# A change to a kernel

A Trainium2 kernel in raw Bass. Each change is traced through the code before it is run; then its result is given, and at the end why.

## The inputs

The reference program's inputs, by name, type and shape:

~~~text
x: float32 [32, 128, 512]
cond_1024: float32 [32, 512]
L0_cond_weight: float32 [512, 512]
L1_cond_Wx: float32 [512, 512]
L1_cond_Wh: float32 [512, 512]
L1_cond_b: float32 [512]
L2_cond_base_layer: float32 [512, 512]
L2_cond_w1: float32 [512, 512]
L2_cond_b1: float32 [512]
L2_cond_w2: float32 [512, 8192]
L2_cond_b2: float32 [8192]
L2_cond_ln_g: float32 [512]
L2_cond_ln_b: float32 [512]
L3_cond_Wx: float32 [512, 2048]
L3_cond_Wh: float32 [512, 2048]
L3_cond_b: float32 [2048]
~~~

## The kernel

This version passes the check below. Parts that the changes do not touch are left out, as marked.

~~~python
import concourse.bass as bass
from concourse import mybir
from contextlib import ExitStack
B, T, D, H, RANK = 32, 128, 512, 512, 8
P = 128
KC = D // P
STEPS = 4
TOK = STEPS * B
TILES = T // STEPS
GATES = 4
GW = GATES * P
RH = RANK // 2
RING = 4
TOP = 13
X1_SHIFT = 5
X2_SHIFT = 6
Z_SHIFT = 23
FIRST_MOVES = 16 * KC
MOVES = 16 * (STEPS - 1) * KC
LN_EPS = 1e-5
L0_EPS = 1e-8
def build(nc, xT, condT, cond, w0, wx1, wh1, b1T, base, hw1, hb1T, hw2, hb2, ln_g, ln_b, wx3, wh3, b3, out):
    fp32 = mybir.dt.float32
    f32r = mybir.dt.float32r
    fp16 = mybir.dt.float16
    i32 = mybir.dt.int32
    ALU = mybir.AluOpType
    ACT = mybir.ActivationFunctionType
    AX = mybir.AxisListType
    ctx = ExitStack()
    with ctx:
        def sb(name, shape, dt=fp32):
            return ctx.enter_context(nc.sbuf_tensor(name, shape, dt))
        def sem(name):
            return ctx.enter_context(nc.semaphore(name))
        def bank(name):
            return ctx.enter_context(nc.psum_tensor(name, [P, 512], fp32))
        def over(name, shape, dt, offset):
            return nc.alloc_sbuf_tensor_at(name, shape, dt, offset=offset)
        w0_hi, w0_lo = sb("w0_hi", [P, KC, D], fp16), sb("w0_lo", [P, KC, D], fp16)
        wx1_hi, wx1_lo = sb("wx1_hi", [P, KC, H], fp16), sb("wx1_lo", [P, KC, H], fp16)
        wh1_hi, wh1_lo = sb("wh1_hi", [P, KC, H], fp16), sb("wh1_lo", [P, KC, H], fp16)
        base_hi, base_lo = sb("base_hi", [P, KC, D], fp16), sb("base_lo", [P, KC, D], fp16)
        a_hi, a_lo = sb("a_hi", [P, KC, 2, P], fp16), sb("a_lo", [P, KC, 2, P], fp16)
        b_hi, b_lo = sb("b_hi", [P, 2, D], fp16), sb("b_lo", [P, 2, D], fp16)
        w0_sq = over("w0_sq", [P, KC, D], fp32, nc.sbuf_base)
        wh3_hi = sb("wh3_hi", [P, KC, KC * GW], fp16)
        wh3_lo = sb("wh3_lo", [P, KC, KC * GW], fp16)
        wh3_staged = over("wh3_staged", [P, KC, KC * GW], fp32, nc.sbuf_base)
        wx3_hi = sb("wx3_hi", [P, KC, KC * GW], f32r)
        ring = over("ring", [P, RING, KC, D], fp32, nc.sbuf_base)
# ... lines 52 to 55 left out
        b2_bc = b3_bc[:].rearrange("p (q n) -> p q n", q=4)
        w1_sb = b3_bc[:].rearrange("p (k n) -> p k n", k=KC)
        ident = sb("ident", [P, P])
        same_b = sb("same_b", [P, B])
        condT_sb = sb("condT_sb", [P, KC, B])
        ysT = sb("ysT", [P, KC, B])
        dT = sb("dT", [P, KC, B])
        rows_at = nc.sbuf_base
        rows = sb("rows", [P, 4, D])
        ln_rows = rows[0:B]
        ae = ln_rows[:, 0]
        a_rows, b_rows = rows[:, 0:2], rows[:, 2:4]
        stats, moments, ln_s = ln_rows[:, 3, 0:6], ln_rows[:, 3, 8:10], ln_rows[:, 3, 12:16]
        absmax = sb("absmax", [P, 11])
        absmax_all = sb("absmax_all", [P, 11])
        exps = sb("exps", [P, 9])
        scales = sb("scales", [P, 9])
        s_w0, s_wx1, s_wh1, s_a, s_wh3, s_h = (scales[:, n:n + 1] for n in (1, 2, 3, 5, 7, 8))
        unscales = sb("unscales", [P, 2])
        un_rnn, un_lstm = unscales[:, 0:1], unscales[:, 1:2]
        l2_scales = sb("l2_scales", [P, 4])
        s_base, s_b = l2_scales[:, 0:1], l2_scales[:, 1:2]
# ... lines 78 to 88 left out
        shared = sb("shared", [P, 3, KC * D])
        xw_step = [shared[:, q].rearrange("p (t n) -> p t n", t=STEPS) for q in range(2)]
        xw_tok = shared[:, 2].rearrange("p (j n) -> p j n", j=KC)
        W0_SLOT, WH1_SLOT, WX1_SLOT = 0, 1, 2
        WX3_SLOT = [0, 1, 2, 0]
        late = sb("late", [P, KC * D])
        x3T = [late[:, TOK * KC * q:TOK * KC * (q + 1)].rearrange("p (k t b) -> p k t b", k=KC, t=STEPS) for q in range(2)]
        x2_16 = late[:, 1024:1536].bitcast(fp16).rearrange("p (h k n) -> p h k n", h=2, k=KC)
        zm = late[:, 1536:1792].rearrange("p (h t b) -> p h t b", h=2, t=STEPS)
        zm16 = late[:, 1792:2048].bitcast(fp16).rearrange("p (h a n) -> p h a n", h=2, a=2)
        xT_sb = [sb(f"xT_sb{q}", [P, KC, STEPS, B]) for q in range(2)]
        x1T = [sb(f"x1T{q}", [P, KC, STEPS, B]) for q in range(2)]
        x2T = [sb("x2T0", [P, KC, STEPS, B]), over("x2T1", [P, KC, STEPS, B], fp32, rows_at)]
# ... lines 102 to 120 left out
        ps_z = bank("ps_z")
        ps_x3 = bank("ps_x3")
        ps_xw = [bank("ps_xw0"), bank("ps_xw1")]
        ps_gates = bank("ps_gates")
        ps_lstm_t = bank("ps_lstm_t")
        ps_rows = [ps_xw[0], ps_xw[1], ps_gates, ps_lstm_t]
        ld_cond = sem("ld_cond")
        ld_w0 = sem("ld_w0")
        ld_wh1 = sem("ld_wh1")
        ld_wx1 = sem("ld_wx1")
        ld_w1 = sem("ld_w1")
        ld_wh3 = [sem(f"ld_wh3_{k}") for k in range(KC)]
        ld_base = sem("ld_base")
        ld_b1 = sem("ld_b1")
        ld_b2 = sem("ld_b2")
# ... lines 136 to 143 left out
        consts_ready = sem("consts_ready")
# ... lines 145 to 157 left out
        absmax_ready = sem("absmax_ready")
        absmax_spread = sem("absmax_spread")
        scales_ready = sem("scales_ready")
        h0_hi, h0_lo = sem("h0_hi"), sem("h0_lo")
        w_hi_ready = sem("w_hi_ready")
        w_lo_ready = sem("w_lo_ready")
        wh3_hi_ready, wh3_lo_ready = sem("wh3_hi_ready"), sem("wh3_lo_ready")
        l2_hi_ready, l2_lo_ready = sem("l2_hi_ready"), sem("l2_lo_ready")
        wx3_hi_ready = sem("wx3_hi_ready")
        wx3_lo_ready = [sem(f"wx3_lo_ready{k}") for k in range(KC)]
        w2_used = sem("w2_used")
        rows_ready = sem("rows_ready")
        a_ps = sem("a_ps")
        m_ready = sem("m_ready")
        m_spread = sem("m_spread")
# ... lines 173 to 210 left out
        lstm_hi_ready = sem("lstm_hi_ready")
        lstm_lo_ready = sem("lstm_lo_ready")
        out_ready = sem("out_ready")
        block = ctx.enter_context(nc.Block())
        TILE_S_LINKS = 5
        def stages(i):
            return [0 <= i + k < TILES for k in (1, 0, -1, -2, 2)]
        HEAD = [-1, 0, 1]
        TAIL = [30, 31, 32, 33]
        def pipeline(engine, iteration, prepare=None, second_setup=None):
            def ahead(i):
                if prepare and i <= TAIL[-1]:
                    prepare(i // 2, i % 2, stages(i), i)
            ahead(HEAD[0])
            for i in HEAD:
                iteration(i // 2, i % 2, stages(i), i)
                if i == 0 and second_setup:
                    second_setup()
                ahead(i + 1)
            with engine.Fori(1, 15) as m:
                for p in range(2):
                    iteration(m, p, [True] * 5, None)
                    if prepare:
                        prepare(m + p, (p + 1) % 2, [True] * 5, None)
            for i in TAIL:
                iteration(i // 2, i % 2, stages(i), i)
                ahead(i + 1)
        def tile_no(m, p, lag):
            return 2 * m + (p - lag)
        def step_no(m, p, lag, s):
            return 8 * m + (4 * (p - lag) + s)
        def turn(m, p, lag):
            return m + (p - lag) // 2
        def wait(engine, sem_, value):
            if not isinstance(value, int) or value > 0:
                engine.wait_ge(sem_, value)
        @block.sync
        def _(sp):
            by_chunk = "(k p) n -> p k n"
            sp.dma_start(condT_sb[:], condT).then_inc(ld_cond, 16)
            sp.dma_start(ln_rows[:, 0], cond).then_inc(ld_cond, 16)
            sp.dma_start(ln_rows[:, 1], ln_g.partition_broadcast(B)).then_inc(ld_cond, 16)
            sp.dma_start(ln_rows[:, 2], ln_b.partition_broadcast(B)).then_inc(ld_cond, 16)
            sp.dma_start(hb1T_sb[:], hb1T).then_inc(ld_cond, 16)
            def load_weight(w, slot, landed):
                sp.dma_start(shared[:, slot].rearrange("p (k n) -> p k n", k=KC), w.rearrange(by_chunk, p=P))\
                  .then_inc(landed, 16)
            load_weight(w0, W0_SLOT, ld_w0)
            sp.dma_start(w1_sb, hw1.rearrange(by_chunk, p=P)).then_inc(ld_w1, 16)
            sp.dma_start(xT_sb[0][:], xT[0]).then_inc(ld_x[0], 16)
            load_weight(wx1, WX1_SLOT, ld_wx1)
            load_weight(wh1, WH1_SLOT, ld_wh1)
            sp.dma_start(xT_sb[1][:], xT[1]).then_inc(ld_x[1], 16)
            sp.dma_start(b1T_sb[:], b1T).then_inc(ld_b1, 16)
            def load_w2(n):
                sp.dma_start(ring[:, n % RING], hw2[n // RANK, n % RANK].rearrange(by_chunk, p=P))\
                  .then_inc(ld_ring[n % RING], 16)
            for n in range(RING):
                load_w2(n)
            sp.wait_ge(u_ps, 1)
            for q in range(4):
                for j in range(RH):
                    sp.dma_start(b2_bc[B * j:B * j + B, q], hb2[q // 2, RH * (q % 2) + j].partition_broadcast(B))\
                      .then_inc(ld_b2, 16)
            for n in range(RING, 2 * RANK):
                sp.wait_ge(w2_used, n - RING + 1)
                load_w2(n)
            sp.dma_start(late[:].rearrange("p (k n) -> p k n", k=KC), base.rearrange(by_chunk, p=P)).then_inc(ld_base, 16)
            for k in range(KC):
                sp.dma_start(wh3_staged[:, k], wh3[P * k:P * k + P]).then_inc(ld_wh3[k], 16)
            for k in range(KC):
                if k < 3:
                    sp.wait_ge(w_lo_ready, 3)
                else:
                    sp.wait_ge(wx3_lo_ready[0], 1)
                sp.dma_start(shared[:, WX3_SLOT[k]], wx3[P * k:P * k + P]).then_inc(ld_wx3[k], 16)
            sp.wait_ge(rows_ready, 4)
            sp.dma_start(b3_bc[:], b3.partition_broadcast(P)).then_inc(ld_b3, 16)
            def iteration(m, p, has, i):
                q1 = (p + 1) % 2
                if has[2]:
                    for j in range(KC):
                        wait(sp, xw_ready, step_no(m, p, 1, j + 1))
                        for s in range(STEPS):
                            sp.dma_start(xw_step[q1][B * j:B * j + B, s], xw_tok[B * s:B * s + B, j])\
                              .then_inc(xw_moved_first[q1] if s == 0 else xw_moved[q1], 16)
                if has[3]:
                    wait(sp, out_ready, step_no(m, p, 2, STEPS))
                    sp.dma_start(out[tile_no(m, p, 2)], x3T[p]).then_inc(st_out[p], 16)
            pipeline(sp, iteration)
            for q in range(2):
                sp.wait_ge(st_out[q], 16 * TILES // 2)
        @block.gpsimd
        def _(pool):
            MAX = bass.bass_isa.ReduceOp.max
            def wx3_low(k):
                pool.wait_ge(ld_wx3[k], 16)
                pool.wait_ge(wx3_hi_ready, k + 1)
                pool.wait_ge(w2_used, 2 * RANK)
                nc.gpsimd.tensor_tensor(wx3_lo[:, k], shared[:, WX3_SLOT[k]], wx3_hi[:, k].bitcast(fp32), ALU.subtract)\
                  .then_inc(wx3_lo_ready[k], 1)
            nc.gpsimd.memset(ident[:], 0.0).then_inc(consts_cleared, 1)
            nc.gpsimd.memset(same_b[:], 0.0).then_inc(consts_cleared, 1)
            nc.gpsimd.memset(cell[:], 0.0).then_inc(consts_ready, 1)
            pool.wait_ge(consts_cleared, 2)
            nc.gpsimd.affine_select(out=ident[:], in_=ident[:], compare_op=ALU.not_equal, fill=1.0, base=0,
                                    pattern=[[-1, P]], channel_multiplier=1).then_inc(consts_ready, 1)
            for g in range(RH):
                nc.gpsimd.affine_select(out=same_b[:], in_=same_b[:], compare_op=ALU.not_equal, fill=1.0,
                                        base=-B * g, pattern=[[-1, B]], channel_multiplier=1)\
                  .then_inc(consts_ready, 1)
                pool.wait_ge(consts_ready, 3 + g)
            def spread(n, columns):
                pool.wait_ge(absmax_ready, n + 1)
                nc.gpsimd.partition_all_reduce(absmax_all[:, columns], absmax[:, columns], P, MAX)\
                  .then_inc(absmax_spread, 1)
            def spread_x():
                nc.gpsimd.partition_all_reduce(m_all[:], m_part[:], P, MAX).then_inc(m_spread, 1)
            spread(0, slice(0, 4))
            pool.wait_ge(m_ready, 1)
            spread_x()
            def second_setup():
                spread(1, slice(4, 7))
                spread(2, slice(7, 11))
            def prepare(m, p, has, i):
                q1 = (p + 1) % 2
                if has[0]:
                    a = tile_no(m, p, -1)
                    wait(pool, ld_x[q1], 16 * (turn(m, p, -1) + 1))
                    wait(pool, ys_ready, 1 if i == -1 else 0)
                    wait(pool, x2_ready, step_no(m, p, 0, 0))
                    nc.gpsimd.tensor_tensor(x1T[q1][:], xT_sb[q1][:], ysT[:].unsqueeze(2).broadcast_to([P, KC, STEPS, B]),
                                            ALU.mult).then_inc(xs_ready, 1)
# ... lines 344 to 360 left out
        def _(act):
            def high(out_, in_, scale):
                return nc.scalar.activation(out_, in_, ACT.Copy, scale=scale)
            def wx3_high(k):
                act.wait_ge(ld_wx3[k], 16)
                nc.scalar.copy(wx3_hi[:, k], shared[:, WX3_SLOT[k]]).then_inc(wx3_hi_ready, 1)
            def weight_high(w_hi, slot, s_w):
                high(w_hi[:].rearrange("p k n -> p (k n)"), shared[:, slot], s_w).then_inc(w_hi_ready, 1)
            act.wait_ge(ln_var_ready, 1)
            nc.scalar.activation(ln_s[:, 1:2], ln_s[:, 0:1], ACT.Sqrt).then_inc(ln_root_ready, 1)
            act.wait_ge(u_ready, 1)
            nc.scalar.activation(hyperT, hyperT, ACT.Gelu).then_inc(hyper_ready, 1)
            act.wait_ge(d_var_ready, 1)
            nc.scalar.activation(root_d, var_d, ACT.Sqrt).then_inc(d_root_ready, 1)
            act.wait_ge(scales_ready, 1)
            weight_high(w0_hi, W0_SLOT, s_w0)
            high(rnn_h16[:, :, 0], condT_sb[:], s_h).then_inc(h0_hi, 1)
            high(lstm_h16[:, 0], condT_sb[:], s_h).then_inc(h0_hi, 1)
            def second_setup():
                act.wait_ge(scales_ready, 2)
                for half in range(2):
                    act.wait_ge(a_ps, half + 1)
                    src = ps_x3 if half == 0 else ps_z
                    high(a_hi[:, :, half], src[:].rearrange("p (k n) -> p k n", k=KC), s_a).then_inc(l2_hi_ready, 1)
                high(b_hi[:], b_rows, s_b).then_inc(l2_hi_ready, 1)
                high(base_hi[:].rearrange("p k n -> p (k n)"), late[:], s_base).then_inc(l2_hi_ready, 1)
                act.wait_ge(scales_ready, 3)
                for k in range(KC):
                    high(wh3_hi[:, k], wh3_staged[:, k], s_wh3).then_inc(wh3_hi_ready, 1)
                act.wait_ge(wh3_lo_ready, KC)
                for k in range(KC - 1):
                    wx3_high(k)
                act.wait_ge(l2_lo_ready, 4)
            def prepare(m, p, has, i):
                q1 = (p + 1) % 2
                if has[2]:
                    wait(act, x2_s_ready, tile_no(m, p, 1) + 1)
                    wait(act, x2_ready, step_no(m, p, 1, STEPS))
                    high(x2_16[:, 0], x2T[q1][:].rearrange("p k t b -> p k (t b)"), x2_s[:, 0:1]).then_inc(x2_hi_ready, 1)
                if has[0]:
                    a = tile_no(m, p, -1)
                    wait(act, tile_s_ready, a + 1)
                    wait(act, xs_ready, a + 1)
                    high(xs16[:, 0], x1T[q1][:].rearrange("p k t b -> p k (t b)"), tile_s[q1][:, 0:1])\
                        .then_inc(xs_hi_ready, 1)
# ... lines 406 to 446 left out
        def _(dve):
            links = [0]
            def link(ins):
                links[0] += 1
                ins.then_inc(dve_set, 1)
                dve.wait_ge(dve_set, links[0])
            def exponents(out_, in_):
                return nc.vector.tensor_scalar(out_.bitcast(i32), in_.bitcast(i32), 0x7F800000, None, ALU.bitwise_and)
            def over_power(out_, in_, top):
                return nc.vector.tensor_scalar(out_.bitcast(i32), in_.bitcast(i32), -1.0, float((127 + 127 + top) << 23),
                                               ALU.mult, ALU.add)
            def low(out_, in_, scale, hi):
                return nc.vector.scalar_tensor_tensor(out_, in_, scale, hi, ALU.mult, ALU.subtract)
            def magnitude(column, x):
                return nc.vector.tensor_reduce(absmax[:, column:column + 1], x, AX.X, ALU.max, apply_absolute_value=True)
# ... lines 462 to 513 left out
            nc.vector.tensor_tensor(dT[:], newton_d, root_d, ALU.mult)
            dve.wait_ge(scales_ready, 1)
            nc.vector.tensor_scalar(m_shift[:, 0:1], scales[:, 0:1], 2.0 ** -(TOP - 3), None, ALU.mult)
            nc.vector.tensor_copy(tile_w[:, 0:1], s_w0)
# ... lines 518 to 520 left out
            def weight_low(n, w_lo, w_hi, slot, s_w):
                dve.wait_ge(w_hi_ready, n + 1)
                low(w_lo[:].rearrange("p k n -> p (k n)"), shared[:, slot], s_w, w_hi[:].rearrange("p k n -> p (k n)"))\
                    .then_inc(w_lo_ready, 1)
            weight_low(0, w0_lo, w0_hi, W0_SLOT, s_w0)
            dve.wait_ge(ld_b1, 16)
            dve.wait_ge(consts_ready, 2 + RH)
            def wx3_low(k):
                dve.wait_ge(wx3_hi_ready, k + 1)
                dve.wait_ge(w2_used, 2 * RANK)
                nc.vector.tensor_tensor(wx3_lo[:, k], shared[:, WX3_SLOT[k]], wx3_hi[:, k].bitcast(fp32), ALU.subtract)\
                  .then_inc(wx3_lo_ready[k], 1)
            def second_setup():
                def low_rank(q):
                    dve.wait_ge(w2_used, RH * (q + 1))
                    nc.vector.tensor_tensor(rows[:, q], ps_rows[q][:], b2_bc[:, q], ALU.add).then_inc(rows_ready, 1)
                dve.wait_ge(ld_b2, 16 * 4 * RH)
                low_rank(0)
                low_rank(1)
                dve.wait_ge(rows_ready, 2)
                magnitude(5, a_rows.rearrange("p h n -> p (h n)"))
                dve.wait_ge(ld_base, 16)
                magnitude(4, late[:])
                low_rank(2)
                low_rank(3)
                dve.wait_ge(rows_ready, 4)
                magnitude(6, b_rows.rearrange("p h n -> p (h n)")).then_inc(absmax_ready, 1)
                def wh3_magnitude(k):
                    dve.wait_ge(ld_wh3[k], 16)
                    return magnitude(7 + k, wh3_staged[:, k])
                wh3_magnitude(0)
                dve.wait_ge(absmax_spread, 2)
                link(nc.vector.tensor_scalar(exps[:, 4:7], absmax_all[:, 4:7], 2.0 ** -60, None, ALU.max))
                link(exponents(exps[:, 4:7], exps[:, 4:7]))
                link(over_power(scales[:, 4:7], exps[:, 4:7], TOP))
                link(nc.vector.tensor_scalar(l2_scales[:, 2:3], s_a, 2.0 ** -Z_SHIFT, None, ALU.mult))
                link(nc.vector.tensor_tensor(l2_scales[:, 3:4], l2_scales[:, 2:3], scales[:, 6:7], ALU.mult))
                link(nc.vector.tensor_tensor(s_base, l2_scales[:, 3:4], scales[:, 4:5], ALU.min))
                link(over_power(l2_scales[:, 2:3], l2_scales[:, 2:3], 0))
                nc.vector.tensor_tensor(s_b, l2_scales[:, 2:3], s_base, ALU.mult).then_inc(scales_ready, 1)
                wh3_magnitude(1)
                wh3_magnitude(2)
                wh3_magnitude(3).then_inc(absmax_ready, 1)
                for half in range(2):
                    dve.wait_ge(l2_hi_ready, half + 1)
                    src = ps_x3 if half == 0 else ps_z
                    low(a_lo[:, :, half], src[:].rearrange("p (k n) -> p k n", k=KC), s_a, a_hi[:, :, half])\
                        .then_inc(l2_lo_ready, 1)
                dve.wait_ge(l2_hi_ready, 3)
                low(b_lo[:], b_rows, s_b, b_hi[:]).then_inc(l2_lo_ready, 1)
                dve.wait_ge(absmax_spread, 3)
                link(nc.vector.tensor_reduce(exps[:, 7:8], absmax_all[:, 7:11], AX.X, ALU.max))
                link(nc.vector.tensor_scalar(exps[:, 7:8], exps[:, 7:8], 2.0 ** -60, None, ALU.max))
                link(exponents(exps[:, 7:8], exps[:, 7:8]))
                over_power(s_wh3, exps[:, 7:8], TOP).then_inc(scales_ready, 1)
                dve.wait_ge(l2_hi_ready, 4)
                low(base_lo[:].rearrange("p k n -> p (k n)"), late[:], s_base, base_hi[:].rearrange("p k n -> p (k n)"))\
                    .then_inc(l2_lo_ready, 1)
                dve.wait_ge(scales_ready, 3)
                link(nc.vector.tensor_tensor(unscales[:, 1:2], s_wh3, s_h, ALU.mult))
                link(over_power(unscales[:, 1:2], unscales[:, 1:2], 0))
                for k in range(KC):
                    dve.wait_ge(wh3_hi_ready, k + 1)
                    low(wh3_lo[:, k], wh3_staged[:, k], s_wh3, wh3_hi[:, k]).then_inc(wh3_lo_ready, 1)
            def prepare(m, p, has, i):
                q1 = (p + 1) % 2
                if has[2]:
                    a = tile_no(m, p, 1)
                    nc.vector.tensor_copy(x2_s[:, 0:1], tile_s[q1][:, 2:3])
                    nc.vector.tensor_tensor(x2_s[:, 1:2], tile_s[q1][:, 2:3], s_base, ALU.mult).then_inc(x2_s_chain, 1)
                    wait(dve, x2_s_chain, a + 1)
                    over_power(x2_s[:, 1:2], x2_s[:, 1:2], 0).then_inc(x2_s_ready, 1)
                if has[0]:
                    a = tile_no(m, p, -1)
                    wait(dve, m_spread, a + 1)
                    nc.vector.tensor_tensor(m_exp[:], m_all[:].broadcast_to([P, 3]), m_least[:], ALU.max)\
                      .then_inc(tile_s_chain, 1)
                    wait(dve, tile_s_chain, TILE_S_LINKS * a + 1)
                    exponents(m_exp[:], m_exp[:]).then_inc(tile_s_chain, 1)
                    wait(dve, tile_s_chain, TILE_S_LINKS * a + 2)
                    over_power(m_scale[:], m_exp[:], TOP).then_inc(tile_s_chain, 1)
                    wait(dve, tile_s_chain, TILE_S_LINKS * a + 3)
                    nc.vector.tensor_tensor(tile_s[q1][:, 0:3], m_scale[:], m_shift[:], ALU.mult).then_inc(tile_s_ready, 1)
                    wait(dve, tile_s_ready, a + 1)
                    nc.vector.tensor_tensor(tile_p[:], tile_s[q1][:, 0:2], tile_w[:], ALU.mult).then_inc(tile_s_chain, 1)
                    wait(dve, tile_s_chain, TILE_S_LINKS * a + 4)
                    over_power(tile_s[q1][:, 3:5], tile_p[:], 0).then_inc(tile_s_chain, 1)
                    wait(dve, tile_s_chain, TILE_S_LINKS * a + 5)
                    nc.vector.tensor_scalar(d_un[:], dT[:], tile_s[q1][:, 3:4], None, ALU.mult)
                if has[2]:
                    wait(dve, x2_hi_ready, tile_no(m, p, 1) + 1)
                    low(x2_16[:, 1], x2T[q1][:].rearrange("p k t b -> p k (t b)"), x2_s[:, 0:1], x2_16[:, 0])\
                        .then_inc(x2_lo_ready, 1)
                if has[0]:
                    wait(dve, xs_hi_ready, tile_no(m, p, -1) + 1)
                    low(xs16[:, 1], x1T[q1][:].rearrange("p k t b -> p k (t b)"), tile_s[q1][:, 0:1], xs16[:, 0])\
                        .then_inc(xs_lo_ready, 1)
            def iteration(m, p, has, i):
                q1 = (p + 1) % 2
                def xw_evac(j):
                    a = tile_no(m, p, 1)
                    wait(dve, xw_ps, step_no(m, p, 1, j + 1))
                    nc.vector.tensor_tensor(xw_tok[:, j], ps_xw[j % 2][:], b3_bc[:, GW * j:GW * j + GW], ALU.add)\
                      .then_inc(xw_ready, 1)
                if i == 1:
                    wx3_low(0)
                if i == -1:
                    weight_low(1, wx1_lo, wx1_hi, WX1_SLOT, s_wx1)
                    weight_low(2, wh1_lo, wh1_hi, WH1_SLOT, s_wh1)
                    dve.wait_ge(h0_hi, 2)
                    low(rnn_h16[:, :, 1], condT_sb[:], s_h, rnn_h16[:, :, 0]).then_inc(h0_lo, 1)
                    low(lstm_h16[:, 1], condT_sb[:], s_h, lstm_h16[:, 0]).then_inc(h0_lo, 1)
                for s in range(STEPS):
                    t, r = step_no(m, p, 2, s), step_no(m, p, 0, s)
# ... lines 635 to 678 left out
                    if has[0] and s == 0:
# ... lines 680 to 684 left out
                        wait(dve, l0_scaled, a + 1)
                        nc.vector.tensor_tensor(x1T[q1][:], x1T[q1][:], xT_sb[q1][:], ALU.add).then_inc(x1_ready, 1)
                    if has[2] and s == 0:
                        a = tile_no(m, p, 1)
                        wait(dve, z_ready, a + 1)
                        nc.vector.tensor_tensor(zm[:].rearrange("p h t b -> p (h t) b"),
                                                ps_z[:, 0:2 * P].rearrange("p (n b) -> p n b", b=B),
                                                same_b[:].unsqueeze(1).broadcast_to([P, 2 * STEPS, B]), ALU.mult)\
                          .then_inc(zm_ready, 1)
                        wait(dve, zm_hi_ready, a + 1)
                        low(zm16[:, 1], zm.rearrange("p h t b -> p h (t b)"), 2.0 ** -Z_SHIFT, zm16[:, 0])\
# ... lines 696 to 728 left out
            pipeline(dve, iteration, prepare, second_setup)
        @block.tensor
        def _(pe):
            pe.wait_ge(consts_ready, 2 + RH)
            pe.wait_ge(ae_ready, 1)
            for k in range(KC):
                last = nc.tensor.transpose(ps_z[:, B * k:B * k + B], ae[:, P * k:P * k + P], ident[0:B, 0:B])
            last.then_inc(aeT_ps, 1)
            pe.wait_ge(ld_w1, 16)
            pe.wait_ge(aeT_ready, 1)
            for oc in range(KC):
                for k in range(KC):
                    last = nc.tensor.matmul(ps_x3[:, B * oc:B * oc + B], w1_sb[:, k, P * oc:P * oc + P], aeT[:, k],
                                            start=(k == 0), stop=(k == KC - 1))
            last.then_inc(u_ps, 1)
            pe.wait_ge(ys_ready, 2)
            for oc in range(KC):
                for k in range(KC):
                    last = nc.tensor.matmul(ps_z[:, B * oc:B * oc + B], w0_sq[:, k, P * oc:P * oc + P], ysq[:, k],
                                            start=(k == 0), stop=(k == KC - 1))
            last.then_inc(dsum_ready, 1)
            pe.wait_ge(hyper_ready, 1)
            def w2_piece(n):
                q, j = n // RH, n % RH
                pe.wait_ge(ld_ring[n % RING], 16 * (n // RING + 1))
                for k in range(KC):
                    last = nc.tensor.matmul(ps_rows[q][B * j:B * j + B, :], hyperT[:, k], ring[:, n % RING, k],
                                            start=(k == 0), stop=(k == KC - 1), tile_position=(0, B * j))
                last.then_inc(w2_used, 1)
            w2_piece(0)
            w2_piece(1)
            W2_BETWEEN = {(-1, 0): (2, 3, 4), (-1, 1): (5, 6), (-1, 2): (7, 8),
                          (0, 0): (9, 10), (0, 1): (11, 12), (0, 2): (13, 14), (0, 3): (15,)}
            def second_setup():
                pe.wait_ge(rows_ready, 2)
                for half in range(2):
                    dst = ps_x3 if half == 0 else ps_z
                    for k in range(KC):
                        last = nc.tensor.transpose(dst[:, P * k:P * k + P], a_rows[:, half, P * k:P * k + P], ident[:])
                    last.then_inc(a_ps, 1)
                pe.wait_ge(l2_lo_ready, 4)
            def split_product(psum, w_parts, x_parts, first=True, final=True):
                (w_hi, w_lo), (x_hi, x_lo) = w_parts, x_parts
                triples = [(w, x) for ws, xs_ in ((w_hi, x_hi), (w_hi, x_lo), (w_lo, x_hi)) for w, x in zip(ws, xs_)]
                for n, (w, x) in enumerate(triples):
                    last = nc.tensor.matmul(psum, w, x, start=(first and n == 0), stop=(final and n == len(triples) - 1))
                return last
            def chunks(w, at):
                return [w[:, k, at:at + P] for k in range(KC)]
            def dense(psum, w_hi, w_lo, x16, outs, **flags):
                for oc in outs:
                    last = split_product(psum[:, TOK * oc:TOK * oc + TOK], (chunks(w_hi, P * oc), chunks(w_lo, P * oc)),
                                         [[x16[:, part, k] for k in range(KC)] for part in range(2)], **flags)
                return last
            def z(half):
                return split_product(ps_z[:, P * half:P * half + P],
                                     [[w[:, k, half] for k in range(KC)] for w in (a_hi, a_lo)],
                                     [[x2_16[:, part, k] for k in range(KC)] for part in range(2)])
            def x3(outs):
                for oc in outs:
                    dense(ps_x3, base_hi, base_lo, x2_16, (oc,), final=False)
                    last = split_product(ps_x3[:, TOK * oc:TOK * oc + TOK],
                                         [[w[:, half, P * oc:P * oc + P] for half in range(2)] for w in (b_hi, b_lo)],
                                         [[zm16[:, part, half] for half in range(2)] for part in range(2)], first=False)
                return last
            def xw(j):
                parts = [(x3_hi, wx3_hi), (x3_hi, wx3_lo), (x3_lo, wx3_hi)]
                for n, (x, w) in enumerate(parts):
                    for k in range(KC):
                        last = nc.tensor.matmul(ps_xw[j % 2][:], x[:, k], w[:, k, GW * j:GW * j + GW],
                                                start=(n == 0 and k == 0), stop=(n == 2 and k == KC - 1))
                return last
# ... lines 801 to 819 left out
            def iteration(m, p, has, i):
# ... lines 821 to 826 left out
                for s in range(STEPS):
                    t, r = step_no(m, p, 2, s), step_no(m, p, 0, s)
                    if has[3]:
                        wait(pe, lstm_lo_ready, t)
                        lstm_product().then_inc(gates_ps, 1)
                    if has[1]:
                        wait(pe, rnn_lo_ready, r)
                        rnn_product().then_inc(rnn_ps, 1)
                    if s == 0 and has[0]:
                        wait(pe, xs_lo_ready, tile_no(m, p, -1) + 1)
                        wait(pe, xw1_ready, tile_no(m, p, 0) + 1 if has[1] else 0)
                        dense(ps_feat, w0_hi, w0_lo, xs16, range(KC)).then_inc(l0_ready, 1)
                    if s == 0 and has[2]:
                        wait(pe, x2_lo_ready, tile_no(m, p, 1) + 1)
                        z(0)
                    if s == 1 and has[2]:
                        wait(pe, zm_lo_ready, tile_no(m, p, 1) + 1)
                        x3((0, 1))
                    if s == 1 and has[0]:
                        wait(pe, x1_lo_ready, tile_no(m, p, -1) + 1)
                        wait(pe, w_lo_ready, 2 if i == -1 else 0)
                        dense(ps_feat, wx1_hi, wx1_lo, x1_16, (0, 1))
                    if i == 1 and s == 2:
                        for k in range(KC):
                            pe.wait_ge(wx3_lo_ready[k], 1)
                        pe.wait_ge(wh3_lo_ready, KC)
                    if s == 2 and has[2]:
                        wait(pe, x3_lo_ready, tile_no(m, p, 1) + 1)
# ... lines 855 to 875 left out
def kernel(**inputs):
# ... lines 877 to 881 left out
    def gates_by_chunk(w):
        return w.reshape(-1, GATES, KC, P).transpose(0, 2, 1, 3).reshape(w.shape[0] if w.ndim > 1 else KC, -1)
# ... lines 884 to 899 left out
    for name, v in arrays.items():
        v = np.ascontiguousarray(v)
        fed[f"in_{name}"] = v
        args.append(nc.dram_tensor(f"in_{name}", v.shape, mybir.dt.from_np(v.dtype), kind="ExternalInput").ap())
    out = nc.dram_tensor("outT", (TILES, P, KC, STEPS, B), mybir.dt.float32, kind="ExternalOutput").ap()
# ... lines 905 to 909 left out
~~~

## The check

Each version is built for the chip and then run in the instruction-level simulator with its race detector on. The run must end, and the outputs must be finite and agree with the reference within bounds. A version can fail by a data race, a semaphore race, a deadlock, NaN or inf, wrong values, a read of memory that it has not written, or a refusal by the build. The simulator fills memory that was never written with NaN and refuses most reads of bytes that still belong to an earlier tile.

## Change 1, to the kernel above

~~~diff
--- before.py
+++ after.py
@@ -10,6 +10,8 @@
 GATES = 4
 GW = GATES * P
 RH = RANK // 2
+BH = B // 2
+ZN = STEPS * BH
 RING = 4
 TOP = 13
 X1_SHIFT = 5
@@ -41,7 +43,7 @@
         wx1_hi, wx1_lo = sb("wx1_hi", [P, KC, H], fp16), sb("wx1_lo", [P, KC, H], fp16)
         wh1_hi, wh1_lo = sb("wh1_hi", [P, KC, H], fp16), sb("wh1_lo", [P, KC, H], fp16)
         base_hi, base_lo = sb("base_hi", [P, KC, D], fp16), sb("base_lo", [P, KC, D], fp16)
-        a_hi, a_lo = sb("a_hi", [P, KC, 2, P], fp16), sb("a_lo", [P, KC, 2, P], fp16)
+        a_hi, a_lo = sb("a_hi", [P, 2, KC, P], fp16), sb("a_lo", [P, 2, KC, P], fp16)
         b_hi, b_lo = sb("b_hi", [P, 2, D], fp16), sb("b_lo", [P, 2, D], fp16)
         w0_sq = over("w0_sq", [P, KC, D], fp32, nc.sbuf_base)
         wh3_hi = sb("wh3_hi", [P, KC, KC * GW], fp16)
@@ -56,7 +58,7 @@
         b2_bc = b3_bc[:].rearrange("p (q n) -> p q n", q=4)
         w1_sb = b3_bc[:].rearrange("p (k n) -> p k n", k=KC)
         ident = sb("ident", [P, P])
-        same_b = sb("same_b", [P, B])
+        same_b = sb("same_b", [P, BH])
         condT_sb = sb("condT_sb", [P, KC, B])
         ysT = sb("ysT", [P, KC, B])
         dT = sb("dT", [P, KC, B])
@@ -64,7 +66,7 @@
         rows = sb("rows", [P, 4, D])
         ln_rows = rows[0:B]
         ae = ln_rows[:, 0]
-        a_rows, b_rows = rows[:, 0:2], rows[:, 2:4]
+        b_rows, a_rows = rows[:, 0:2], rows[:, 2:4]
         stats, moments, ln_s = ln_rows[:, 3, 0:6], ln_rows[:, 3, 8:10], ln_rows[:, 3, 12:16]
         absmax = sb("absmax", [P, 11])
         absmax_all = sb("absmax_all", [P, 11])
@@ -90,12 +92,13 @@
         xw_step = [shared[:, q].rearrange("p (t n) -> p t n", t=STEPS) for q in range(2)]
         xw_tok = shared[:, 2].rearrange("p (j n) -> p j n", j=KC)
         W0_SLOT, WH1_SLOT, WX1_SLOT = 0, 1, 2
+        b_halves = shared[:, 2, 0:2 * D].rearrange("p (h n) -> p h n", h=2)
         WX3_SLOT = [0, 1, 2, 0]
         late = sb("late", [P, KC * D])
         x3T = [late[:, TOK * KC * q:TOK * KC * (q + 1)].rearrange("p (k t b) -> p k t b", k=KC, t=STEPS) for q in range(2)]
         x2_16 = late[:, 1024:1536].bitcast(fp16).rearrange("p (h k n) -> p h k n", h=2, k=KC)
-        zm = late[:, 1536:1792].rearrange("p (h t b) -> p h t b", h=2, t=STEPS)
-        zm16 = late[:, 1792:2048].bitcast(fp16).rearrange("p (h a n) -> p h a n", h=2, a=2)
+        zm = late[:, 1536:1536 + TOK].rearrange("p (h t b) -> p h t b", h=2, t=STEPS)
+        zm16 = late[:, 1792:1792 + TOK].bitcast(fp16).rearrange("p (a h n) -> p a h n", a=2, h=2)
         xT_sb = [sb(f"xT_sb{q}", [P, KC, STEPS, B]) for q in range(2)]
         x1T = [sb(f"x1T{q}", [P, KC, STEPS, B]) for q in range(2)]
         x2T = [sb("x2T0", [P, KC, STEPS, B]), over("x2T1", [P, KC, STEPS, B], fp32, rows_at)]
@@ -123,6 +126,7 @@
         ps_xw = [bank("ps_xw0"), bank("ps_xw1")]
         ps_gates = bank("ps_gates")
         ps_lstm_t = bank("ps_lstm_t")
+        ps_turned = [ps_x3, ps_z]
         ps_rows = [ps_xw[0], ps_xw[1], ps_gates, ps_lstm_t]
         ld_cond = sem("ld_cond")
         ld_w0 = sem("ld_w0")
@@ -166,6 +170,7 @@
         wx3_hi_ready = sem("wx3_hi_ready")
         wx3_lo_ready = [sem(f"wx3_lo_ready{k}") for k in range(KC)]
         w2_used = sem("w2_used")
+        b_moved = sem("b_moved")
         rows_ready = sem("rows_ready")
         a_ps = sem("a_ps")
         m_ready = sem("m_ready")
@@ -211,6 +216,10 @@
         lstm_hi_ready = sem("lstm_hi_ready")
         lstm_lo_ready = sem("lstm_lo_ready")
         out_ready = sem("out_ready")
+        def a_turned(n, half):
+            return ps_turned[n][:].rearrange("p (c b) -> p c b", b=B)[:, :, BH * half:BH * half + BH]
+        def a_part(a, n, half):
+            return a[:, half, 2 * n:2 * n + 2].rearrange("p k c -> p (k c)").rearrange("p (c b) -> p c b", b=BH)
         block = ctx.enter_context(nc.Block())
         TILE_S_LINKS = 5
         def stages(i):
@@ -263,22 +272,33 @@
             sp.dma_start(xT_sb[1][:], xT[1]).then_inc(ld_x[1], 16)
             sp.dma_start(b1T_sb[:], b1T).then_inc(ld_b1, 16)
             def load_w2(n):
-                sp.dma_start(ring[:, n % RING], hw2[n // RANK, n % RANK].rearrange(by_chunk, p=P))\
+                sp.dma_start(ring[:, n % RING], hw2[1 - n // RANK, n % RANK].rearrange(by_chunk, p=P))\
                   .then_inc(ld_ring[n % RING], 16)
             for n in range(RING):
                 load_w2(n)
             sp.wait_ge(u_ps, 1)
             for q in range(4):
                 for j in range(RH):
-                    sp.dma_start(b2_bc[B * j:B * j + B, q], hb2[q // 2, RH * (q % 2) + j].partition_broadcast(B))\
+                    sp.dma_start(b2_bc[B * j:B * j + B, q], hb2[1 - q // 2, RH * (q % 2) + j].partition_broadcast(B))\
                       .then_inc(ld_b2, 16)
             for n in range(RING, 2 * RANK):
+                if n == RANK:
+                    for k in range(KC):
+                        sp.dma_start(wh3_staged[:, k], wh3[P * k:P * k + P]).then_inc(ld_wh3[k], 16)
+                    sp.dma_start(late[:].rearrange("p (k n) -> p k n", k=KC), base.rearrange(by_chunk, p=P)).then_inc(ld_base, 16)
+                    sp.wait_ge(rows_ready, 2)
+                    sp.wait_ge(w_lo_ready, 3)
+                    for q in range(2):
+                        for j in range(RH):
+                            for h in range(2):
+                                at = BH * (RH * q + j)
+                                sp.dma_start(b_halves[at:at + BH, h], rows[B * j + BH * h:B * j + BH * h + BH, q])\
+                                  .then_inc(b_moved, 16)
                 sp.wait_ge(w2_used, n - RING + 1)
                 load_w2(n)
-            sp.dma_start(late[:].rearrange("p (k n) -> p k n", k=KC), base.rearrange(by_chunk, p=P)).then_inc(ld_base, 16)
             for k in range(KC):
-                sp.dma_start(wh3_staged[:, k], wh3[P * k:P * k + P]).then_inc(ld_wh3[k], 16)
-            for k in range(KC):
+                if k == 2:
+                    sp.wait_ge(l2_lo_ready, 1)
                 if k < 3:
                     sp.wait_ge(w_lo_ready, 3)
                 else:
@@ -315,9 +335,9 @@
             pool.wait_ge(consts_cleared, 2)
             nc.gpsimd.affine_select(out=ident[:], in_=ident[:], compare_op=ALU.not_equal, fill=1.0, base=0,
                                     pattern=[[-1, P]], channel_multiplier=1).then_inc(consts_ready, 1)
-            for g in range(RH):
+            for g in range(RANK):
                 nc.gpsimd.affine_select(out=same_b[:], in_=same_b[:], compare_op=ALU.not_equal, fill=1.0,
-                                        base=-B * g, pattern=[[-1, B]], channel_multiplier=1)\
+                                        base=-BH * g, pattern=[[-1, BH]], channel_multiplier=1)\
                   .then_inc(consts_ready, 1)
                 pool.wait_ge(consts_ready, 3 + g)
             def spread(n, columns):
@@ -330,8 +350,8 @@
             pool.wait_ge(m_ready, 1)
             spread_x()
             def second_setup():
-                spread(1, slice(4, 7))
-                spread(2, slice(7, 11))
+                spread(1, slice(7, 11))
+                spread(2, slice(4, 7))
             def prepare(m, p, has, i):
                 q1 = (p + 1) % 2
                 if has[0]:
@@ -378,19 +398,20 @@
             high(lstm_h16[:, 0], condT_sb[:], s_h).then_inc(h0_hi, 1)
             def second_setup():
                 act.wait_ge(scales_ready, 2)
-                for half in range(2):
-                    act.wait_ge(a_ps, half + 1)
-                    src = ps_x3 if half == 0 else ps_z
-                    high(a_hi[:, :, half], src[:].rearrange("p (k n) -> p k n", k=KC), s_a).then_inc(l2_hi_ready, 1)
-                high(b_hi[:], b_rows, s_b).then_inc(l2_hi_ready, 1)
-                high(base_hi[:].rearrange("p k n -> p (k n)"), late[:], s_base).then_inc(l2_hi_ready, 1)
-                act.wait_ge(scales_ready, 3)
                 for k in range(KC):
                     high(wh3_hi[:, k], wh3_staged[:, k], s_wh3).then_inc(wh3_hi_ready, 1)
+                act.wait_ge(scales_ready, 3)
+                act.wait_ge(b_moved, 16 * 2 * RANK)
+                high(b_hi[:], b_halves, s_b).then_inc(l2_hi_ready, 1)
+                high(base_hi[:].rearrange("p k n -> p (k n)"), late[:], s_base).then_inc(l2_hi_ready, 1)
+                for n in range(2):
+                    act.wait_ge(a_ps, n + 1)
+                    for half in range(2):
+                        high(a_part(a_hi, n, half), a_turned(n, half), s_a).then_inc(l2_hi_ready, 1)
                 act.wait_ge(wh3_lo_ready, KC)
                 for k in range(KC - 1):
                     wx3_high(k)
-                act.wait_ge(l2_lo_ready, 4)
+                act.wait_ge(l2_lo_ready, 6)
             def prepare(m, p, has, i):
                 q1 = (p + 1) % 2
                 if has[2]:
@@ -524,32 +545,39 @@
                     .then_inc(w_lo_ready, 1)
             weight_low(0, w0_lo, w0_hi, W0_SLOT, s_w0)
             dve.wait_ge(ld_b1, 16)
-            dve.wait_ge(consts_ready, 2 + RH)
+            dve.wait_ge(consts_ready, 2 + RANK)
             def wx3_low(k):
                 dve.wait_ge(wx3_hi_ready, k + 1)
                 dve.wait_ge(w2_used, 2 * RANK)
                 nc.vector.tensor_tensor(wx3_lo[:, k], shared[:, WX3_SLOT[k]], wx3_hi[:, k].bitcast(fp32), ALU.subtract)\
                   .then_inc(wx3_lo_ready[k], 1)
+            def low_rank(q):
+                dve.wait_ge(w2_used, RH * (q + 1))
+                nc.vector.tensor_tensor(rows[:, q], ps_rows[q][:], b2_bc[:, q], ALU.add).then_inc(rows_ready, 1)
             def second_setup():
-                def low_rank(q):
-                    dve.wait_ge(w2_used, RH * (q + 1))
-                    nc.vector.tensor_tensor(rows[:, q], ps_rows[q][:], b2_bc[:, q], ALU.add).then_inc(rows_ready, 1)
-                dve.wait_ge(ld_b2, 16 * 4 * RH)
-                low_rank(0)
-                low_rank(1)
-                dve.wait_ge(rows_ready, 2)
-                magnitude(5, a_rows.rearrange("p h n -> p (h n)"))
+                for k in range(KC):
+                    dve.wait_ge(ld_wh3[k], 16)
+                    last = magnitude(7 + k, wh3_staged[:, k])
+                last.then_inc(absmax_ready, 1)
                 dve.wait_ge(ld_base, 16)
                 magnitude(4, late[:])
+                magnitude(6, b_rows.rearrange("p h n -> p (h n)"))
+                dve.wait_ge(absmax_spread, 2)
+                link(nc.vector.tensor_reduce(exps[:, 7:8], absmax_all[:, 7:11], AX.X, ALU.max))
+                link(nc.vector.tensor_scalar(exps[:, 7:8], exps[:, 7:8], 2.0 ** -60, None, ALU.max))
+                link(exponents(exps[:, 7:8], exps[:, 7:8]))
+                over_power(s_wh3, exps[:, 7:8], TOP).then_inc(scales_ready, 1)
+                dve.wait_ge(scales_ready, 2)
+                link(nc.vector.tensor_tensor(unscales[:, 1:2], s_wh3, s_h, ALU.mult))
+                link(over_power(unscales[:, 1:2], unscales[:, 1:2], 0))
+                for k in range(KC):
+                    dve.wait_ge(wh3_hi_ready, k + 1)
+                    low(wh3_lo[:, k], wh3_staged[:, k], s_wh3, wh3_hi[:, k]).then_inc(wh3_lo_ready, 1)
                 low_rank(2)
                 low_rank(3)
                 dve.wait_ge(rows_ready, 4)
-                magnitude(6, b_rows.rearrange("p h n -> p (h n)")).then_inc(absmax_ready, 1)
-                def wh3_magnitude(k):
-                    dve.wait_ge(ld_wh3[k], 16)
-                    return magnitude(7 + k, wh3_staged[:, k])
-                wh3_magnitude(0)
-                dve.wait_ge(absmax_spread, 2)
+                magnitude(5, a_rows.rearrange("p h n -> p (h n)")).then_inc(absmax_ready, 1)
+                dve.wait_ge(absmax_spread, 3)
                 link(nc.vector.tensor_scalar(exps[:, 4:7], absmax_all[:, 4:7], 2.0 ** -60, None, ALU.max))
                 link(exponents(exps[:, 4:7], exps[:, 4:7]))
                 link(over_power(scales[:, 4:7], exps[:, 4:7], TOP))
@@ -558,30 +586,15 @@
                 link(nc.vector.tensor_tensor(s_base, l2_scales[:, 3:4], scales[:, 4:5], ALU.min))
                 link(over_power(l2_scales[:, 2:3], l2_scales[:, 2:3], 0))
                 nc.vector.tensor_tensor(s_b, l2_scales[:, 2:3], s_base, ALU.mult).then_inc(scales_ready, 1)
-                wh3_magnitude(1)
-                wh3_magnitude(2)
-                wh3_magnitude(3).then_inc(absmax_ready, 1)
-                for half in range(2):
-                    dve.wait_ge(l2_hi_ready, half + 1)
-                    src = ps_x3 if half == 0 else ps_z
-                    low(a_lo[:, :, half], src[:].rearrange("p (k n) -> p k n", k=KC), s_a, a_hi[:, :, half])\
-                        .then_inc(l2_lo_ready, 1)
-                dve.wait_ge(l2_hi_ready, 3)
-                low(b_lo[:], b_rows, s_b, b_hi[:]).then_inc(l2_lo_ready, 1)
-                dve.wait_ge(absmax_spread, 3)
-                link(nc.vector.tensor_reduce(exps[:, 7:8], absmax_all[:, 7:11], AX.X, ALU.max))
-                link(nc.vector.tensor_scalar(exps[:, 7:8], exps[:, 7:8], 2.0 ** -60, None, ALU.max))
-                link(exponents(exps[:, 7:8], exps[:, 7:8]))
-                over_power(s_wh3, exps[:, 7:8], TOP).then_inc(scales_ready, 1)
-                dve.wait_ge(l2_hi_ready, 4)
+                dve.wait_ge(l2_hi_ready, 1)
+                low(b_lo[:], b_halves, s_b, b_hi[:]).then_inc(l2_lo_ready, 1)
+                dve.wait_ge(l2_hi_ready, 2)
                 low(base_lo[:].rearrange("p k n -> p (k n)"), late[:], s_base, base_hi[:].rearrange("p k n -> p (k n)"))\
                     .then_inc(l2_lo_ready, 1)
-                dve.wait_ge(scales_ready, 3)
-                link(nc.vector.tensor_tensor(unscales[:, 1:2], s_wh3, s_h, ALU.mult))
-                link(over_power(unscales[:, 1:2], unscales[:, 1:2], 0))
-                for k in range(KC):
-                    dve.wait_ge(wh3_hi_ready, k + 1)
-                    low(wh3_lo[:, k], wh3_staged[:, k], s_wh3, wh3_hi[:, k]).then_inc(wh3_lo_ready, 1)
+                for n in range(2):
+                    for half in range(2):
+                        dve.wait_ge(l2_hi_ready, 3 + 2 * n + half)
+                        low(a_part(a_lo, n, half), a_turned(n, half), s_a, a_part(a_hi, n, half)).then_inc(l2_lo_ready, 1)
             def prepare(m, p, has, i):
                 q1 = (p + 1) % 2
                 if has[2]:
@@ -622,6 +635,11 @@
                     wait(dve, xw_ps, step_no(m, p, 1, j + 1))
                     nc.vector.tensor_tensor(xw_tok[:, j], ps_xw[j % 2][:], b3_bc[:, GW * j:GW * j + GW], ALU.add)\
                       .then_inc(xw_ready, 1)
+                if i == 0:
+                    dve.wait_ge(ld_b2, 16 * 4 * RH)
+                    low_rank(0)
+                    low_rank(1)
+                    dve.wait_ge(rows_ready, 2)
                 if i == 1:
                     wx3_low(0)
                 if i == -1:
@@ -688,8 +706,8 @@
                         a = tile_no(m, p, 1)
                         wait(dve, z_ready, a + 1)
                         nc.vector.tensor_tensor(zm[:].rearrange("p h t b -> p (h t) b"),
-                                                ps_z[:, 0:2 * P].rearrange("p (n b) -> p n b", b=B),
-                                                same_b[:].unsqueeze(1).broadcast_to([P, 2 * STEPS, B]), ALU.mult)\
+                                                ps_z[:, 0:TOK].rearrange("p (n b) -> p n b", b=BH),
+                                                same_b[:].unsqueeze(1).broadcast_to([P, 2 * STEPS, BH]), ALU.mult)\
                           .then_inc(zm_ready, 1)
                         wait(dve, zm_hi_ready, a + 1)
                         low(zm16[:, 1], zm.rearrange("p h t b -> p h (t b)"), 2.0 ** -Z_SHIFT, zm16[:, 0])\
@@ -729,7 +747,7 @@
             pipeline(dve, iteration, prepare, second_setup)
         @block.tensor
         def _(pe):
-            pe.wait_ge(consts_ready, 2 + RH)
+            pe.wait_ge(consts_ready, 2 + RANK)
             pe.wait_ge(ae_ready, 1)
             for k in range(KC):
                 last = nc.tensor.transpose(ps_z[:, B * k:B * k + B], ae[:, P * k:P * k + P], ident[0:B, 0:B])
@@ -757,16 +775,18 @@
                 last.then_inc(w2_used, 1)
             w2_piece(0)
             w2_piece(1)
-            W2_BETWEEN = {(-1, 0): (2, 3, 4), (-1, 1): (5, 6), (-1, 2): (7, 8),
-                          (0, 0): (9, 10), (0, 1): (11, 12), (0, 2): (13, 14), (0, 3): (15,)}
+            W2_BETWEEN = {(-1, 0): (2, 3, 4), (-1, 1): (5, 6), (-1, 2): (7,)}
             def second_setup():
-                pe.wait_ge(rows_ready, 2)
-                for half in range(2):
-                    dst = ps_x3 if half == 0 else ps_z
-                    for k in range(KC):
-                        last = nc.tensor.transpose(dst[:, P * k:P * k + P], a_rows[:, half, P * k:P * k + P], ident[:])
+                for n in range(RANK, 2 * RANK):
+                    w2_piece(n)
+                pe.wait_ge(rows_ready, 4)
+                for n in range(2):
+                    for k in range(2):
+                        for q in range(2):
+                            at = P * (2 * k + q)
+                            last = nc.tensor.transpose(ps_turned[n][:, at:at + P],
+                                                       a_rows[:, q, P * (2 * n + k):P * (2 * n + k) + P], ident[:])
                     last.then_inc(a_ps, 1)
-                pe.wait_ge(l2_lo_ready, 4)
             def split_product(psum, w_parts, x_parts, first=True, final=True):
                 (w_hi, w_lo), (x_hi, x_lo) = w_parts, x_parts
                 triples = [(w, x) for ws, xs_ in ((w_hi, x_hi), (w_hi, x_lo), (w_lo, x_hi)) for w, x in zip(ws, xs_)]
@@ -780,16 +800,19 @@
                     last = split_product(psum[:, TOK * oc:TOK * oc + TOK], (chunks(w_hi, P * oc), chunks(w_lo, P * oc)),
                                          [[x16[:, part, k] for k in range(KC)] for part in range(2)], **flags)
                 return last
+            def of_half(x, half):
+                return x.rearrange("p (t b) -> p t b", t=STEPS)[:, :, BH * half:BH * half + BH]
             def z(half):
-                return split_product(ps_z[:, P * half:P * half + P],
-                                     [[w[:, k, half] for k in range(KC)] for w in (a_hi, a_lo)],
-                                     [[x2_16[:, part, k] for k in range(KC)] for part in range(2)])
+                return split_product(ps_z[:, ZN * half:ZN * half + ZN],
+                                     [[w[:, half, k] for k in range(KC)] for w in (a_hi, a_lo)],
+                                     [[of_half(x2_16[:, part, k], half) for k in range(KC)] for part in range(2)])
             def x3(outs):
                 for oc in outs:
-                    dense(ps_x3, base_hi, base_lo, x2_16, (oc,), final=False)
-                    last = split_product(ps_x3[:, TOK * oc:TOK * oc + TOK],
-                                         [[w[:, half, P * oc:P * oc + P] for half in range(2)] for w in (b_hi, b_lo)],
-                                         [[zm16[:, part, half] for half in range(2)] for part in range(2)], first=False)
+                    dense(ps_x3, base_hi, base_lo, x2_16, (oc,))
+                    for half in range(2):
+                        last = split_product(of_half(ps_x3[:, TOK * oc:TOK * oc + TOK], half),
+                                             [[w[:, half, P * oc:P * oc + P]] for w in (b_hi, b_lo)],
+                                             [[zm16[:, part, half]] for part in range(2)], first=False)
                 return last
             def xw(j):
                 parts = [(x3_hi, wx3_hi), (x3_hi, wx3_lo), (x3_lo, wx3_hi)]
@@ -838,6 +861,7 @@
                         dense(ps_feat, w0_hi, w0_lo, xs16, range(KC)).then_inc(l0_ready, 1)
                     if s == 0 and has[2]:
                         wait(pe, x2_lo_ready, tile_no(m, p, 1) + 1)
+                        wait(pe, l2_lo_ready, 6 if i == 1 else 0)
                         z(0)
                     if s == 1 and has[2]:
                         wait(pe, zm_lo_ready, tile_no(m, p, 1) + 1)
~~~

### Trace

1. Hunks in order.
- Constants `BH` = 16, `ZN` = 64.
- `a_hi`/`a_lo` become [P, 2, KC, P], same bytes.
- `same_b` becomes [P, 16].
- `b_rows` and `a_rows` swap places in `rows`.
- `b_halves` aliases `shared` slot 2. `zm` and `zm16` shrink inside `late`.
- `ps_turned`, semaphore `b_moved`, helpers `a_turned` and `a_part` are new.
- sync: `hw2`/`hb2` halves swap; `wh3`, `base` and 16 row moves are issued at n == 8; wx3 load 2 waits on `l2_lo_ready`.
- gpsimd: 8 selects; the spreads swap columns.
- scalar and vector: wh3 goes before layer 2; `low_rank(0)`, `(1)` move to i == 0.
- tensor: pieces 8..15 and the transposes sit in `second_setup`; z and x3 work by batch half; the `l2_lo_ready` wait moves to i == 1.

2. Constants. `consts_ready` gets cell 1, ident 1, then one per g, so `3 + g` is every increment so far; the total is 2 + 8 = `2 + RANK`, as both waiters ask. Fill holds where p - 16g - b = 0, a mask for rows numbered 16*rank + b. The per-g wait orders each in-place select behind the last one.

3. Is the swap of a and b consistent? n = 0..7 loads `hw2[1 - n // RANK]` = `hw2[1]`, formerly b. Those pieces go to q = 0, 1, and bias `hb2[1]` goes with them; `b_rows` is `rows[:, 0:2]`. n = 8..15 give a in q = 2, 3. Consistent.

4. Do the row moves place ranks properly? Rank 4q + j, batch 16h + b' sits at `rows[32j + 16h + b', q]` and goes to partition 16(4q + j) + b', half h. That is the mask's numbering. There are 2*4*2 = 16 moves, so 256 increments = `16 * 2 * RANK`. The full total is awaited, so sharing one semaphore does no harm. Sources are ordered by `rows_ready` 2; the destination's last readers (wx1) by `w_lo_ready` 3.

5. Who overwrites the sources? `x2T1` lies at `rows_at`: 2 KiB, exactly `rows[:, 0]`. Tile 1 belongs to i = 1. By then the vector engine has passed `l2_hi_ready` 1, which the scalar engine gives after `b_moved` 256. `magnitude(6)` is earlier in the same vector queue, with semaphore waits after it. A write of `x2T1` during i = 0 would now matter, but the old order put the low-rank rows there after i = 0, and tile 1's recurrence is at i = 1. The exact vector lines are left out.

6. Could wx3 load 2 overwrite `b_halves`? It waits `l2_lo_ready` 1, the first `low(b_lo...)`, which itself waited for `b_hi`. Loads 0 and 1 use slots 0 and 1. Closed.

7. Deadlock through the ring? Loads 4..7 need `w2_used` 1..4; pieces 0, 1 and then 2..7 in i = -1 supply 8. At n = 8 the sync queue waits for `rows_ready` 2: vector i = 0, needing `w2_used` 8 and `ld_b2`, both independent of load 8. `w_lo_ready` 3 comes from vector i = -1. Loads 8..11 follow with `w2_used` 5..8 already met; loads 12..15 need 9..12, from pieces 8..11 in tensor `second_setup`. No cycle. The (0, s) keys vanish from `W2_BETWEEN`; its lookup is left out.

8. `second_setup` counts. Vector raises `absmax_ready` to 2 after columns 7..10; gpsimd spreads those, `absmax_spread` 2. `s_wh3` raises `scales_ready` to 2; scalar makes `wh3_hi`; vector makes `wh3_lo`. Then `low_rank(2)`, `(3)` need `w2_used` 12 and 16. `magnitude(5)` gives `absmax_ready` 3; columns 4 and 6 were written earlier on that queue. Spread 3, then `scales_ready` 3 at `s_b`. Scalar needs 3 and `b_moved`. `l2_hi_ready` runs b 1, base 2, a 3..6; the vector waits are 1, 2, `3 + 2n + half` = 3..6. `l2_lo_ready` ends at 6. Scalar's `wh3_lo_ready` KC wait still protects `wh3_staged` from `wx3_hi`. Nothing here waits on a later item.

9. Early loads. `wh3_staged` covers 4*2048*4 = 32 KiB, the bytes of `wx3_hi`, whose first write remains behind `wh3_lo_ready`. `late` takes base after `w2_used` 4 instead of 12. Aliases of either region in omitted lines cannot be judged.

10. Transposed layout. For n, chunk pair 2n + k, `at = P * (2k + q)`: column = 256k + 128q + 32j + b, so c = 8k + 4q + j. `a_turned` gives [P, 16, 16]; `a_part` maps 2*128 columns to [16, 16] with column 16*rank + b' in chunk 2n + k. Matches. The last chunk: n = 1, k = 1, 384..511.

11. Are these PSUM reads collision-free? Scalar reads (n=0, half=0) of `ps_x3` and increments to 3, then reads (0, 1) of the same bank. Vector after `l2_hi_ready` 3 may read (0, 0) of `ps_x3`. No semaphore orders those two reads. The Trainium skill's PSUM page says that two engines reading one bank and quadrant together collide, reads included. Formerly each bank had a single scalar read, finished before the vector read. How close can they come? Vector must first finish `low(base_lo...)`, 2048 elements, begun after `l2_hi_ready` 2: about 2.1 us at one element per cycle. Scalar's four 256-element reads after base take roughly 0.4 us each, about 1.6 us, provided `a_ps` is there. The transposes were possible from `rows_ready` 4, before the whole scale chain. So they do not overlap in simulated time by this estimate, and both are reads of disjoint columns, no data conflict by bytes. It is a weakness, not a certain fault.

12. Does moving the `l2_lo_ready` wait uncover the banks? Between `second_setup` and `z(0)` at i = 1 the printed tensor code writes `ps_feat` and the recurrence bank; `ps_z` waits for 6, and `x3` comes later in the queue. `i` is None inside the loop, giving 0, and i = 1 is the first trip with has[2]. `ps_gates` and `ps_lstm_t` are free, because `rows_ready` 4 was awaited.

13. Products. `z(half)`: weights [128, 128], moving [P, 4, 16], output 64 contiguous columns; 64 elements on each side. `zm` views `ps_z[:, 0:128]` as 8 by 16, order half, t, b'. `zm` has 128 floats from 1536; `zm16` has 256 fp16 from 1792, part first, then half, as `zm16[:, part, half]` reads. `x3`: `dense` starts and fills 128 columns, then each half adds into a strided [4, 16] output with `first=False`. The start bits were set by that `dense`; a later oc's start clears bits only, after this oc is finished. `stop` on `dense` has no effect on the bits, by the same page. The [P, 64] against [P, 4, 16] shapes agree in count; whether a builder check wants equal ranks is not shown.

14. Weighing. Values, counts and aliases agree everywhere printed. The riskiest new accesses are the paired scalar and vector reads of `ps_turned[n]`, separated by the long `base_lo` ahead of the vector read rather than by a semaphore. The riskiest written alias, `b_halves`, is closed by `sp.wait_ge(l2_lo_ready, 1)`. The forecast is a pass, with a bank conflict as the main alternative.

Verdict before the run: it passes the check (chance of passing: 69 in 100).

### Result

The version failed with a data race.

~~~text
PsumBankConflict: PSUM bank conflict (core 0): DVE READ(ps_x3) and the earlier Activation READ(ps_x3) both use PSUM bank 3, partitions 0-31, and nothing orders them: the earlier instruction is Activation instruction #29 and engine DVE is only synchronized with Activation instructions through #28.
Prior Instruction I-509 : ACT Activation out=[dt.float16@a_hi_set+512:[[1024, 128], [1, 256]]] in=[dt.float32@ps_x3_set+16:[[512, 128], [32, 16], [1, 16]], 0, dt.float32@scales_set+5:[[9, 128], [1, 1]], 0] func=ActivationFunctionType.Copy  update:S[l2_hi_ready]++1
Current Instruction I-1155 : DVE TensorScalarPtr wait:S[l2_hi_ready]>=3 out=[dt.float16@a_lo_set:[[1024, 128], [1, 256]]] in=[dt.float32@ps_x3_set:[[512, 128], [32, 16], [1, 16]], dt.float32@scales_set+5:[[9, 128], [1, 1]], dt.float16@a_hi_set:[[1024, 128], [1, 256]]] op0=AluOpType.mult reverse0=False op1=AluOpType.subtract reverse1=False apply_transpose=False is_tensor_scalar_addr=False is_scalar_tensor_tensor=True is_tensor_tensor_scan=False negate_second_output=False  update:S[l2_lo_ready]++1
~~~

## Why change 1 failed

Another version passed the same check. Against the failing version:

~~~diff
--- before.py
+++ after.py
@@ -592,8 +592,8 @@
                 low(base_lo[:].rearrange("p k n -> p (k n)"), late[:], s_base, base_hi[:].rearrange("p k n -> p (k n)"))\
                     .then_inc(l2_lo_ready, 1)
                 for n in range(2):
+                    dve.wait_ge(l2_hi_ready, 4 + 2 * n)
                     for half in range(2):
-                        dve.wait_ge(l2_hi_ready, 3 + 2 * n + half)
                         low(a_part(a_lo, n, half), a_turned(n, half), s_a, a_part(a_hi, n, half)).then_inc(l2_lo_ready, 1)
             def prepare(m, p, has, i):
                 q1 = (p + 1) % 2
@@ -808,11 +808,11 @@
                                      [[of_half(x2_16[:, part, k], half) for k in range(KC)] for part in range(2)])
             def x3(outs):
                 for oc in outs:
-                    dense(ps_x3, base_hi, base_lo, x2_16, (oc,))
+                    dense(ps_x3, base_hi, base_lo, x2_16, (oc,), final=False)
                     for half in range(2):
                         last = split_product(of_half(ps_x3[:, TOK * oc:TOK * oc + TOK], half),
                                              [[w[:, half, P * oc:P * oc + P]] for w in (b_hi, b_lo)],
-                                             [[zm16[:, part, half]] for part in range(2)], first=False)
+                                             [[zm16[:, part, half]] for part in range(2)], first=False, final=(half == 1))
                 return last
             def xw(j):
                 parts = [(x3_hi, wx3_hi), (x3_hi, wx3_lo), (x3_lo, wx3_hi)]
~~~

The race is in `second_setup`, in the split of layer two's `a`. The scalar engine turns each bank of `ps_turned` into `a_hi` with two activations, one per `half`, each raising `l2_hi_ready`; the vector engine waits `dve.wait_ge(l2_hi_ready, 3 + 2 * n + half)`. At n = 0, half = 0 that is 3: the `b`, `base` and first `a` activations are done. It lets I-1155 read `ps_x3` while I-509, the half = 1 activation reading `ps_x3_set+16`, is still unordered; it would raise the count to 4. Both read bank 3, partitions 0-31. The columns are disjoint, but the rule goes by bank and quadrant, reads included; the PSUM skill page states it and the message applies it.

The first repair hunk waits `4 + 2 * n` before either half, so both scalar reads of that bank have finished: 4 for `ps_x3`, 6 for `ps_z`. That orders the pair, a cure. The second hunk moves the `stop` flag and does not bear on this message.

In the passing kernel each bank had one activation, and `half + 1` covered it.

On a chip, the same page reports collision errors and wrong data for scalar and vector reads that overlap. Whether these two would overlap in time was not run; nothing in the code forbids it.

The trace in hindsight. Step 11 found the exact pair and its rule, then closed it by timing: "So they do not overlap in simulated time by this estimate". The assumption was that the checker needs overlap, and that about 2.1 us of `base_lo` work always outlasts the scalar reads. A race detector asks what a semaphore orders, and the step itself had written "No semaphore orders those two reads". Counting increments was enough: wait 3, second read gives 4. The estimate also assumed `a_ps` arrived early, which no wait on the vector side guarantees. Step 14 then ranked a certain fault as the alternative.

Step 8 checked that the counts 3..6 are reached, not which reads they cover. Step 5's account of when `x2T1` is written rests on assertion, though no run faulted it. Step 13's remark that `stop` does not affect the bits agrees with the skill page; the message does not concern it, and the passing version changes that flag anyway.

To carry over. When a change splits one engine's read of a PSUM bank into several, check that another engine's wait covers the last read of that bank, not merely the one whose data it needs; elapsed-time estimates do not order accesses.
